# A change to a kernel

A Trainium2 kernel in raw Bass. Each change is traced through the code before it is run; then its result is given, and at the end why.

## The inputs

From the reference program:

~~~python
kernel_name = 'mk_adj_resnorm_d2_adj_r2_af69b3'
_drawn_inputs = setup_inputs
def setup_inputs(seed: int=0):
    np.random.seed(seed)
    _w = jnp.asarray
    def _rec_inputs():
        import jax
        import jax.numpy as jnp
        _gk = jax.random.key(seed)
        x = -0.000929 + 1 * jax.random.normal(jax.random.fold_in(_gk, 1), (8, 2048, 64), jnp.float32)
        _a = jax.random.bernoulli(jax.random.fold_in(_gk, 2), 0.000976562, (8, 2048, 2048))
        _a = jnp.logical_or(_a, jnp.eye(2048, dtype=bool))
        _af = _a.astype(jnp.float32)
        _af = _af * jax.random.uniform(jax.random.fold_in(_gk, 3), (8, 2048, 2048), jnp.float32, 0.05, 1)
        adj = _af
        return (x, adj)
    x, adj = _rec_inputs()
    def _L0_gnn_setup():
        import jax, jax.numpy as jnp
        import numpy as np
        B, N, C, R = (4, 2048, 64, 16)
        EPS = 1e-12
        key = jax.random.key(seed)
        k_x, k_w, k_u = jax.random.split(key, 3)
        x = jax.random.normal(k_x, (B, N, C), dtype=jnp.float32)
        W = jax.random.uniform(k_w, (B, N, N), dtype=jnp.float32)
        U = 0.01 * jax.random.normal(k_u, (N, R), dtype=jnp.float32)
        w_scale = jnp.asarray(1.0, dtype=jnp.float32)
        return {'x': x, 'W': W, 'U': U, 'w_scale': w_scale}
    _L0_gnn_all = _L0_gnn_setup()
    _L0_gnn_in = {k: v for k, v in _L0_gnn_all.items() if k in ('U', 'w_scale')}
    del _L0_gnn_all
    def _L1_gnn_setup():
        import jax, jax.numpy as jnp
        import numpy as np
        key = jax.random.key(seed)
        k1, k2 = jax.random.split(key)
        B, N, D = (16, 1024, 64)
        nodes = jax.random.normal(k1, (B, N, D), dtype=jnp.float32)
        edges = jax.random.uniform(k2, (B, N, N), dtype=jnp.float32)
        return {'nodes': nodes, 'edges': edges}
    _L1_gnn_all = _L1_gnn_setup()
    _L1_gnn_in = {k: v for k, v in _L1_gnn_all.items() if k in ()}
    del _L1_gnn_all
    return {'x': x, 'adj': adj, 'L0_gnn_U': _L0_gnn_in['U'], 'L0_gnn_w_scale': _L0_gnn_in['w_scale']}
def setup_inputs(seed=0):
    import zlib
    import numpy as np
    out = dict(_drawn_inputs(seed))
    spreads = {}
    factors = {'L0_gnn_U': 64.0}
    for name, (base, spread) in spreads.items():
        noise = np.random.default_rng([zlib.crc32(name.encode()), seed]).standard_normal(out[name].shape)
        drawn = base * np.exp(spread * noise) if base else spread * noise
        out[name] = jnp.asarray(drawn.astype(out[name].dtype))
    for name, factor in factors.items():
        out[name] = (out[name] * factor).astype(out[name].dtype)
    return out
~~~

## The kernel

This version passes the check below. Lines that stand in the diff are not repeated here, as marked.

~~~python
from contextlib import ExitStack
import concourse.bass as bass
from concourse import mybir
ALU = mybir.AluOpType
ACT = mybir.ActivationFunctionType
F32 = mybir.dt.float32
BF16 = mybir.dt.bfloat16
AX = mybir.AxisListType
P = 128
B, N, C = 8, 2048, 64
R = 16
NB = N // P
G = 4
NG = NB // G
SW = G * P
EPS_DEG = 1e-12
EPS_LN = 1e-5
TERMS = 8
H, M, L = 0, 1, 2
STAT_PARTS = (H, M, H, M, L, H, L, M)
MOVE_PARTS = (H, H, M, M, H, L, M, L)
# ... lines 22 to 31 stand in the diff
    for _r in range(G):
# ... lines 33 to 38 stand in the diff
            return ctx.enter_context(nc.sbuf_tensor(name, shape, dt))
        def sem(name):
            return ctx.enter_context(nc.semaphore(name))
        w_sb = sb("w_sb", [P, NB, N])
# ... lines 43 to 50 stand in the diff
        pick = sb("pick", [P, 1])
        row_parts = sb("row_parts", [P, NB, NG])
        deg = sb("deg", [P, NB])
        d_sb = sb("d_sb", [P, NB])
        scaled_d = sb("scaled_d", [P, NB])
        w_low = sb("w_low", [P, NB])
        w_up = sb("w_up", [P, NB])
        denom = sb("denom", [P, NB])
        scale_sb = sb("scale_sb", [P, 1])
        minus_half = sb("minus_half", [P, NB])
        mean = sb("mean", [P, 2, G])
        var = sb("var", [P, 2, G])
        rstd = sb("rstd", [P, 2, G])
        acc = [ctx.enter_context(nc.psum_tensor(f"acc{c}", [P, SW], F32)) for c in range(NG)]
        ps_w = [ctx.enter_context(nc.psum_tensor(f"ps_w{i}", [P, SW], F32)) for i in range(2)]
        ps_a = [ctx.enter_context(nc.psum_tensor(f"ps_a{i}", [P, SW], F32)) for i in range(2)]
        x_res = k_sb[:, 0:NB * C].rearrange("p (n c) -> p n c", c=C)
        y_sb = k_sb[:, NB * C:NB * C + SW]
        t_sb = [k_sb[:, NB * C + SW + i * G * C:NB * C + SW + (i + 1) * G * C].rearrange("p (n c) -> p n c", c=C)
                for i in range(2)]
        def in_w(row, cols, dt=F32):
            ap = w_sb[:, row, 0:cols]
            return ap if dt == F32 else ap.bitcast(dt)
        u_nat = in_w(12, NB * R).rearrange("p (n r) -> p n r", r=R)
        u_rest = w_sb[:, 12, 512:512 + NB * R].rearrange("p (n r) -> p n r", r=R)
        u_part = [w_sb[:, 12, 1024 + 128 * i:1024 + 128 * (i + 1)].bitcast(BF16).rearrange("p (n r) -> p n r", r=R)
                  for i in range(3)]
        ident_b = w_sb[:, 12, 1536:1600].bitcast(BF16)
        cat_stat = in_w(13, NB * P // 2, BF16).rearrange("p (n g r) -> p n g r", g=TERMS, r=R)
        cat_move = in_w(14, NB * P // 2, BF16).rearrange("p (n g r) -> p n g r", g=TERMS, r=R)
        move_all = in_w(15, N // 2, BF16)
        small_in = sem("small_in")
        ident_made = sem("ident_made")
        const_made = sem("const_made")
        u_split = sem("u_split")
# ... lines 86 to 93 stand in the diff
        low_summed = sem("low_summed")
        v_ready = sem("v_ready")
        gate_ready = sem("gate_ready")
        wt_ready = sem("wt_ready")
        s_ready = sem("s_ready")
        wt_kept = sem("wt_kept")
        k_ready = sem("k_ready")
        acc0_zero = sem("acc0_zero")
        col_ready = sem("col_ready")
        col_out = sem("col_out")
        col_turned = sem("col_turned")
        deg_step = sem("deg_step")
        d_ready = sem("d_ready")
        z_ready = sem("z_ready")
        used_straight = sem("used_straight")
        kt_ready = sem("kt_ready")
        kt_kept = sem("kt_kept")
        up_summed = sem("up_summed")
        wu_ready = sem("wu_ready")
        wu_kept = sem("wu_kept")
        scratch_free = sem("scratch_free")
        y_ready = sem("y_ready")
        y_out = [sem(f"y_out{i}") for i in (1, 2)]
        yn_ready = [sem(f"yn_ready{i}") for i in (1, 2)]
        ln_step = [sem(f"ln_step{i}") for i in (1, 2)]
        var_ready = [sem(f"var_ready{i}") for i in (1, 2)]
        rstd_ready = [sem(f"rstd_ready{i}") for i in (1, 2)]
        ln_ready = [sem(f"ln_ready{i}") for i in (1, 2)]
        den_step = sem("den_step")
        freed = sem("freed")
        adj_v = adj.rearrange("b (n p) m -> b p n m", p=P)
        x_v = x.rearrange("b (n p) c -> b p n c", p=P)
        out_v = out.rearrange("b (n p) c -> b p n c", p=P)
        def first_col(i, j, r):
            return i * G + r if i == j else j * G
        def k_strip(i, j, r):
            w = (SW - P * r) if i == j else SW
            at = K_AT[(i, j, r)]
            return k_sb[:, at:at + w]
        def turned_cols(i, j, r):
            return (i * G + r + 1, G - 1 - r) if i == j else (j * G, G)
        def k_turned(i, j, r):
            w = turned_cols(i, j, r)[1] * P
            at = K_AT[(i, j, r)] + (P if i == j else 0)
            return k_sb[:, at:at + w]
        def pe_setup(pe):
            pe.wait_ge(u_split, 6 + 2 * TERMS)
            for n in range(2 * NB):
                if n >= 2:
                    pe.wait_ge(u_kept, n - 1)
                cat = (cat_stat if n < NB else cat_move)[:, n % NB, :, :].rearrange("p g r -> p (g r)")
                pe.matmul(ps_w[n % 2][:, 0:P], cat, ident_b, start=True, stop=True).then_inc(u_turned, 1)
            pe.wait_ge(u_kept, 2 * NB)
        def pe_p1_strip(pe, b, s):
            j, i, r = STRIPS[s]
            row = i * G + r
# ... lines 150 to 160 stand in the diff
            if s >= 2:
                pe.wait_ge(wt_kept, b * NS + s - 1)
            for q in range(blocks):
# ... lines 164 to 188 stand in the diff
            return [(j, r % 2, i * G + r, k_strip(i, j, r), (P * r if i == j else 0)) for r in range(G)]
        def turned(i, j):
            if i != j:
                at = K_AT[(i, j, 0)]
                quad = k_sb[:, at:at + G * SW].rearrange("p (r m) -> p r m", r=G)
                return [(i, q % 2, j * G + q, quad[:, :, q * P:(q + 1) * P], 0) for q in range(G)]
            found = []
            for r in range(G - 1):
                for q in range(r + 1, G):
                    at = K_AT[(i, i, r)] + (q - r) * P
                    found.append((i, q % 2, i * G + q, k_sb[:, at:at + P], r * P))
            return found
        def pe_products(pe, products, begun):
            for c, half, m, rhs, at in products:
                width = rhs.shape[-1] * (rhs.shape[1] if len(rhs.shape) == 3 else 1)
                mm = pe.matmul(acc[c][64 * half:64 * half + 64, at:at + width], z_sb[:, m, :], rhs,
                               start=(c, half) not in begun, stop=True, skip_group_check=True,
                               tile_position=(0, 64 * half))
                begun.add((c, half))
            return mm
        def pe_turn(pe, b, t):
            i, j, r = TURNS[t]
            c0, blocks = turned_cols(i, j, r)
            if t >= 2:
                pe.wait_ge(kt_kept, b * NT + t - 1)
            for q in range(blocks):
                m = pe.transpose(ps_a[t % 2][:, q * P:(q + 1) * P], k_turned(i, j, r)[:, q * P:(q + 1) * P], ident[:, :])
            m.then_inc(kt_ready, 1)
            if t >= 2:
                pe.wait_ge(wu_kept, b * NT + t - 1)
            for q in range(blocks):
                m = pe.transpose(ps_w[t % 2][:, q * P:(q + 1) * P], w_sb[:, i * G + r, (c0 + q) * P:(c0 + q + 1) * P],
                                 ident[:, :])
            m.then_inc(wu_ready, 1)
        def pe_yn(pe, b, ln, c):
            pe.wait_ge(y_out[ln], b * NG + c + 1)
            for q in range(G):
                m = pe.matmul(acc[c][:, q * C:(q + 1) * C], y_sb[:, q * P:(q + 1) * P], fold[:, :],
                              start=True, stop=True)
            m.then_inc(yn_ready[ln], 1)
        def pe_p2(pe, b):
            pe.wait_ge(wt_kept, b * NS + NS)
            pe.wait_ge(z_ready, b + 1)
# ... lines 232 to 239 stand in the diff
                if i == j:
                    m.then_inc(y_ready, 1)
            for s, (i, j) in enumerate(SUPERS):
                pe_products(pe, straight(i, j), begun).then_inc(used_straight, 1)
                turns = [t for t in range(NT) if TURNS[t][:2] == (i, j)]
                for t in turns[:2]:
                    pe_turn(pe, b, t)
                if s > 0:
# ... lines 248 to 256 stand in the diff
            return [(c, m % 2, m, w_sb[:, c * G:(c + 1) * G, m * P:(m + 1) * P], 0) for m, c in pairs]
        def pe_w1(pe, b3, b1):
            begun = set()
            strips = list(range(NS)) if b1 is not None else []
            by_j = [[s for s in strips if STRIPS[s][0] == j] for j in range(NG)]
            if b3 is not None:
                pe.wait_ge(wu_kept, b3 * NT + NT)
                for k in range(NG):
                    pe.wait_ge(ln_ready[0], b3 * NG + k + 1)
                    products = p3_products(k)
                    among = by_j[k - 2] if k >= 2 else []
                    share = -(-len(products) // (len(among) + 1))
                    for n in range(len(among) + 1):
                        part = products[n * share:(n + 1) * share]
                        if part:
                            m = pe_products(pe, part, begun)
                            if (n + 1) * share >= len(products):
                                m.then_inc(freed, 1)
                        if n < len(among):
                            pe_p1_strip(pe, b1, among[n])
                m = None
# ... lines 278 to 293 stand in the diff
                if n < NB:
                    dst = u_stat[:, n * P:(n + 1) * P]
                else:
# ... lines 297 to 304 stand in the diff
            j, i, r = STRIPS[s]
            w = ((j + 1) * G - first_col(i, j, r)) * P
            act.wait_ge(v_ready, b * NS + s + 1)
            act.activation(ps_a[s % 2][:, 0:w], ps_a[s % 2][:, 0:w], ACT.Sigmoid).then_inc(gate_ready, 1)
        def act_keep_wt(act, b, s):
            j, i, r = STRIPS[s]
            c0, row = first_col(i, j, r), i * G + r
            blocks = (j + 1) * G - c0
            act.wait_ge(s_ready, b * NS + s + 1)
            act.activation(w_sb[:, c0:c0 + blocks, row * P:(row + 1) * P],
                           ps_w[s % 2][:, 0:blocks * P].rearrange("p (q m) -> p q m", q=blocks),
                           ACT.Copy).then_inc(wt_kept, 1)
        def act_p1(act, b, js):
            for j in js:
                mine = [s for s in range(NS) if STRIPS[s][0] == j]
                act_row_sums(act, b, j)
                act_gate(act, b, mine[0])
                for s in mine:
                    if s + 1 in mine:
                        act_gate(act, b, s + 1)
                    act_keep_wt(act, b, s)
        def act_y_out(act, b, ln, c):
            if ln == 0:
                act.wait_ge(y_ready, b * NG + c + 1)
            else:
                act.wait_ge(freed, b * NG + NG)
            if c > 0:
                act.wait_ge(yn_ready[ln], b * NG + c)
            act.activation(y_sb, acc[c][:, :], ACT.Copy).then_inc(y_out[ln], 1)
        def act_p2(act, b):
            for t, (i, j, r) in enumerate(TURNS):
                act.wait_ge(used_straight, b * len(SUPERS) + SUPERS.index((i, j)) + 1)
# ... lines 337 to 345 stand in the diff
                    act_p1(act, b1, (0, 1))
                for c in range(NG):
                    act_y_out(act, b3, 1, c)
                if b1 is not None:
                    act_p1(act, b1, (2, 3))
            else:
                act_p1(act, b1, range(NG))
        def dve_setup(v):
            v.memset(ones[:, :], 1.0).then_inc(const_made, 1)
            v.memset(pick[:, :], 0.0).then_inc(const_made, 1)
            v.memset(row_parts[:, :, :], 0.0).then_inc(const_made, 1)
            v.memset(w_up[:, :], 0.0).then_inc(const_made, 1)
            v.memset(minus_half[:, :], -0.5).then_inc(const_made, 1)
            v.wait_ge(const_made, 2)
            for g in range(4):
                v.memset(pick[32 * g:32 * g + 1, :], 1.0).then_inc(const_made, 1)
            v.wait_ge(ident_made, 2)
            v.wait_ge(small_in, 32)
            v.tensor_copy(ident_b, ident[:, :]).then_inc(u_split, 1)
            v.tensor_tensor(fold[:, :], ident[:, 0:C], ident[:, C:P], ALU.add).then_inc(const_made, 1)
            v.tensor_copy(u_part[H], u_nat).then_inc(u_split, 1)
            v.wait_ge(u_split, 2)
            v.tensor_tensor(u_rest, u_nat, u_part[H], ALU.subtract).then_inc(u_split, 1)
            v.wait_ge(u_split, 3)
            v.tensor_copy(u_part[M], u_rest).then_inc(u_split, 1)
            v.wait_ge(u_split, 4)
            v.tensor_tensor(u_nat, u_rest, u_part[M], ALU.subtract).then_inc(u_split, 1)
            v.wait_ge(u_split, 5)
            v.tensor_copy(u_part[L], u_nat).then_inc(u_split, 1)
            v.wait_ge(u_split, 6)
# ... lines 376 to 406 stand in the diff
            v.wait_ge(deg_step, b * 8 + 5)
            v.tensor_tensor(deg[:, :], deg[:, :], denom[:, :], ALU.add).then_inc(deg_step, 1)
            v.wait_ge(deg_step, b * 8 + 6)
            v.tensor_scalar(deg[:, :], deg[:, :], EPS_DEG, None, ALU.max).then_inc(deg_step, 1)
            v.wait_ge(d_ready, b + 1)
            v.wait_ge(z_in, b * 16 + 16)
            v.tensor_scalar(scaled_d[:, :], d_sb[:, :], scale_sb[:, 0:1], None, ALU.mult).then_inc(deg_step, 1)
            v.tensor_tensor(z_sb[:, :, :], z_sb[:, :, :], d_sb[:, :].unsqueeze(2).to_broadcast([P, NB, C]),
                            ALU.mult).then_inc(z_ready, 1)
        def dve_p2(v, b):
            for t, (i, j, r) in enumerate(TURNS):
                c0, blocks = turned_cols(i, j, r)
                row = i * G + r
                if j == NG - 1 and i < NG - 1:
                    v.tensor_reduce(w_up[:, row:row + 1], w_sb[:, row, (i + 1) * SW:N], AX.X,
                                    ALU.add).then_inc(up_summed, 1)
# ... lines 423 to 429 stand in the diff
            return ap.unsqueeze(2).to_broadcast([P, G, C])
        LN_STEPS = (7, 10)
        def dve_ln_center(v, b, ln, c):
            t, mu, sq = t_sb[c % 2], mean[:, c % 2, :], acc[c][:, G * C:2 * G * C].rearrange("p (n c) -> p n c", c=C)
            yn = acc[c][:, 0:G * C].rearrange("p (n c) -> p n c", c=C)
            step = ln_step[ln]
            done = (b * NG + c) * LN_STEPS[ln]
            v.wait_ge(yn_ready[ln], b * NG + c + 1)
            if ln == 0:
                v.tensor_tensor(t, yn, wide(scaled_d[:, c * G:(c + 1) * G]), ALU.mult).then_inc(step, 1)
                if c == 0:
                    v.wait_ge(xres_in, b * 16 + 16)
                v.wait_ge(step, done + 1)
                v.tensor_tensor(t, t, chunk(x_res, c), ALU.add).then_inc(step, 1)
                done = done + 2
            else:
                v.tensor_tensor(t, yn, chunk(z_sb, c), ALU.add).then_inc(step, 1)
                v.wait_ge(step, done + 1)
                v.tensor_tensor(t, t, wide(denom[:, c * G:(c + 1) * G]), ALU.mult).then_inc(step, 1)
                v.wait_ge(step, done + 2)
                v.tensor_scalar(sq, t, 0.0, None, ALU.max).then_inc(step, 1)
                v.wait_ge(step, done + 3)
                v.scalar_tensor_tensor(out=t, in0=t, scalar=0.0, in1=sq, op0=ALU.min, op1=ALU.add).then_inc(step, 1)
                v.wait_ge(step, done + 4)
                v.tensor_tensor(t, t, chunk(z_sb, c), ALU.add).then_inc(step, 1)
                done = done + 5
            v.wait_ge(step, done)
            v.tensor_reduce(mu, t, AX.X, ALU.add).then_inc(step, 1)
            v.wait_ge(step, done + 1)
            v.tensor_scalar(mu, mu, 1.0 / C, None, ALU.mult).then_inc(step, 1)
            v.wait_ge(step, done + 2)
            v.tensor_tensor(t, t, wide(mu), ALU.subtract).then_inc(step, 1)
            v.wait_ge(step, done + 3)
            v.tensor_tensor(sq, t, t, ALU.mult).then_inc(step, 1)
            v.wait_ge(step, done + 4)
            v.tensor_reduce(var[:, c % 2, :], sq, AX.X, ALU.add).then_inc(step, 1)
            v.wait_ge(step, done + 5)
            v.tensor_scalar(var[:, c % 2, :], var[:, c % 2, :], 1.0 / C, EPS_LN, ALU.mult, ALU.add)\
             .then_inc(var_ready[ln], 1)
            if ln == 1 and c == 0:
                v.memset(acc[0][:, :], 0.0).then_inc(acc0_zero, 1)
        def dve_ln_scale(v, b, ln, c):
# ... lines 472 to 485 stand in the diff
            v.wait_ge(den_step, b * 2 + 1)
# ... lines 487 to 509 stand in the diff
            g.affine_select(ident[:, :], ident[:, :], pattern=[[1, P]], compare_op=ALU.is_equal, fill=0.0,
                            base=0, channel_multiplier=-1).then_inc(ident_made, 1)
        def pool_d(g, b):
            g.wait_ge(deg_step, b * 8 + 7)
            g.tensor_tensor(d_sb[:, :], deg[:, :], minus_half[:, :], ALU.pow).then_inc(d_ready, 1)
        def pool_rstd(g, b, ln):
            for c in range(NG):
                g.wait_ge(var_ready[ln], b * NG + c + 1)
                if c >= 2:
                    g.wait_ge(ln_ready[ln], b * NG + c - 1)
# ... lines 520 to 558 stand in the diff
        @block.tensor
        def _(pe):
            pe_setup(pe)
            pe.wait_ge(const_made, 10)
            pe.wait_ge(ident_made, 2)
            pe_w1(pe, None, 0)
            pe_p2(pe, 0)
            with pe.Fori(0, B - 1, 1) as b:
                pe_w1(pe, b, b + 1)
                pe_p2(pe, b + 1)
            pe_w1(pe, B - 1, None)
        @block.scalar
        def _(act):
            act_setup(act)
            act_w1(act, None, 0)
            act_p2(act, 0)
            with act.Fori(0, B - 1, 1) as b:
                act_w1(act, b, b + 1)
                act_p2(act, b + 1)
            act_w1(act, B - 1, None)
        @block.vector
        def _(v):
# ... lines 581 to 591 stand in the diff
            pool_setup(g)
            pool_d(g, 0)
            pool_rstd(g, 0, 0)
            with g.Fori(0, B - 1, 1) as b:
                pool_rstd(g, b, 1)
                pool_d(g, b + 1)
                pool_rstd(g, b + 1, 0)
            pool_rstd(g, B - 1, 1)
        @block.sync
        def _(sp):
            sp.dma_start(u_nat, u.rearrange("(n p) r -> p n r", p=P)).then_inc(small_in, 16)
            sp.dma_start(scale_sb[:, :], w_scale.to_broadcast([P, 1])).then_inc(small_in, 16)
            sp_w1(sp, None, 0)
            sp_p2(sp, 0)
            with sp.Fori(0, B - 1, 1) as b:
                sp_w1(sp, b, b + 1)
# ... lines 608 to 613 stand in the diff
    from concourse import mybir as _mybir
    from concourse.bass_utils import run_bass_kernel_spmd as _run
    nc = _bacc.Bacc("TRN2", target_bir_lowering=False, num_devices=1)
    arrays, args = {}, []
    for name in ("x", "adj", "L0_gnn_U", "L0_gnn_w_scale"):
        a = _np.ascontiguousarray(inputs[name])
        if name == "L0_gnn_w_scale":
            a = a.reshape(1, 1)
        arrays[f"in_{name}"] = a
        args.append(nc.dram_tensor(f"in_{name}", a.shape, _mybir.dt.from_np(a.dtype), kind="ExternalInput").ap())
    args.append(nc.dram_tensor("out_x", (B, N, C), F32, kind="ExternalOutput").ap())
    args.append(nc.dram_tensor("u_scratch", (P, N), BF16, kind="Internal").ap())
    build(nc, *args)
    r = _run(nc, [arrays], core_ids=[0])
    return r.results[0]["out_x"]
~~~

## The check

Each version is built for the chip and then run in the instruction-level simulator with its race detector on. The run must end, and the outputs must be finite and agree with the reference within bounds. A version can fail by a data race, a semaphore race, a deadlock, NaN or inf, wrong values, a read of memory that it has not written, or a refusal by the build. The simulator fills memory that was never written with NaN and refuses most reads of bytes that still belong to an earlier tile.

## Change 1, to the kernel above

~~~diff
--- before.py
+++ after.py
@@ -22,10 +22,22 @@
 STRIPS = [(j, i, r) for j in range(NG) for i in range(j + 1) for r in range(G)]
 NS = len(STRIPS)
 STRIP_NO = {s: n for n, s in enumerate(STRIPS)}
+SUMS_AFTER = {}
+for _j in range(NG):
+    for _i in range(_j + 1):
+        _s = STRIP_NO[(_j, _i, G - 1)] + 2
+        if _j == 0:
+            _s = STRIP_NO[(2, 0, 2)]
+        if _j == 1:
+            _s = STRIP_NO[(2, 0, 3)] + 2 * _i
+        if _j == NG - 1 == _i:
+            continue
+        SUMS_AFTER.setdefault(_s, []).append((_i, _j))
+DEGREES_AFTER = [STRIP_NO[(2, 2, 1)], STRIP_NO[(2, 2, 3)], STRIP_NO[(3, 1, 0)]]
 SUPERS = [(i, j) for i in range(NG) for j in reversed(range(i, NG))]
 TURNS = [(i, j, r) for i, j in SUPERS for r in range(G) if not (i == j and r == G - 1)]
 NT = len(TURNS)
-TURN_NO = {s: n for n, s in enumerate(TURNS)}
+LAST_TURN = {(i, j): n for n, (i, j, r) in enumerate(TURNS)}
 K_AT = {}
 _at = 0
 for _i, _j in SUPERS:
@@ -33,6 +45,7 @@
         K_AT[(_i, _j, _r)] = _at
         _at += SW if _i != _j else SW - P * _r
 K_COLS = _at
+COL_OUTS = 2 * (NG - 1) + 1
 def build(nc, x, adj, u, w_scale, out, u_scratch):
     with ExitStack() as ctx:
         def sb(name, shape, dt=F32):
@@ -43,8 +56,8 @@
         k_sb = sb("k_sb", [P, K_COLS])
         z_sb = sb("z_sb", [P, NB, C])
         u_stat = sb("u_stat", [P, N], BF16)
-        u_move = sb("u_move", [P, SW], BF16)
-        colsum_sb = sb("colsum_sb", [P, SW // 2])
+        colsum_sb = sb("colsum_sb", [P, SW])
+        u_move = [colsum_sb[:, i * SW // 2:(i + 1) * SW // 2].bitcast(BF16) for i in range(2)]
         ident = sb("ident", [P, P])
         fold = sb("fold", [P, C])
         ones = sb("ones", [P, 32])
@@ -86,8 +99,9 @@
         u_turned = sem("u_turned")
         u_kept = sem("u_kept")
         u_stored = sem("u_stored")
-        w_in = [sem(f"w_in{j}") for j in range(NG)]
-        move_in = sem("move_in")
+        w_row = [sem(f"w_row{n}") for n in range(NB)]
+        w_col = {(i, j): sem(f"w_col{i}{j}") for j in range(NG) for i in range(j)}
+        move_in = [sem(f"move_in{i}") for i in range(2)]
         z_in = sem("z_in")
         xres_in = sem("xres_in")
         out_stored = sem("out_stored")
@@ -150,11 +164,11 @@
             c0 = first_col(i, j, r)
             blocks = (j + 1) * G - c0
             if (i, r) == (0, 0):
-                pe.wait_ge(move_in, b * 16 * NG + 16 * (j + 1))
+                pe.wait_ge(move_in[j % 2], b * 32 + 16 * (j // 2 + 1))
             if s >= 2:
                 pe.wait_ge(k_ready, b * NS + s - 1)
             off = (c0 - j * G) * P
-            pe.matmul(ps_a[s % 2][:, 0:blocks * P], u_stat[:, row * P:(row + 1) * P], u_move[:, off:SW],
+            pe.matmul(ps_a[s % 2][:, 0:blocks * P], u_stat[:, row * P:(row + 1) * P], u_move[j % 2][:, off:SW],
                       start=True, stop=True).then_inc(v_ready, 1)
             if (i, r) == (0, 0):
                 pe.wait_ge(low_summed, b * NB + (j + 1) * G)
@@ -164,25 +178,29 @@
                 t = pe.transpose(ps_w[s % 2][:, q * P:(q + 1) * P],
                                  w_sb[:, c0 + q, row * P:(row + 1) * P], ident[:, :])
             t.then_inc(wt_ready, 1)
-        def pe_colsum(pe, b3, b, j):
-            pe.wait_ge(k_ready, b * NS + STRIP_NO[(j, j, G - 1)] + 1)
-            if j == 0:
-                pe.wait_ge(acc0_zero, b + 1)
-            elif b3 is not None:
-                pe.wait_ge(var_ready[1], b3 * NG + j + 1)
-            for i in range(j + 1):
-                for r in range(G if i < j else G - 1):
-                    rhs = k_strip(i, j, r) if i < j else k_turned(i, j, r)
-                    c = 0 if i < j else (r + 1) * P
-                    m = pe.matmul(acc[j][32 * r:32 * r + 32, c:SW], ones[:, :], rhs,
-                                  start=(i == 0 and j > 0), stop=True, skip_group_check=True,
-                                  tile_position=(0, 32 * r))
-            m.then_inc(col_ready, 1)
+        def pe_colsum(pe, b3, b, i, j):
+            rows = G if i < j else G - 1
+            pe.wait_ge(k_ready, b * NS + STRIP_NO[(j, i, rows - 1)] + 1)
+            if i == 0:
+                if j == 0:
+                    pe.wait_ge(acc0_zero, b + 1)
+                elif b3 is not None:
+                    pe.wait_ge(var_ready[1], b3 * NG + j + 1)
+            for r in range(rows):
+                rhs = k_strip(i, j, r) if i < j else k_turned(i, j, r)
+                c = 0 if i < j else (r + 1) * P
+                m = pe.matmul(acc[j][32 * r:32 * r + 32, c:SW], ones[:, :], rhs,
+                              start=(i == 0 and j > 0), stop=True, skip_group_check=True,
+                              tile_position=(0, 32 * r))
+            if i == j:
+                m.then_inc(col_ready, 1)
         def pe_colturn(pe, b, j):
-            for h in range(2):
-                pe.wait_ge(col_out, b * 2 * NG + 2 * j + h + 1)
-                for q in range(2):
-                    m = pe.matmul(acc[j][:, 2 * h + q:2 * h + q + 1], colsum_sb[:, q * P:(q + 1) * P], pick[:, :],
+            parts = 2 if j < NG - 1 else 1
+            for h in range(parts):
+                pe.wait_ge(col_out, b * COL_OUTS + 2 * j + h + 1)
+                for q in range(G // parts):
+                    at = h * (G // parts) + q
+                    m = pe.matmul(acc[j][:, at:at + 1], colsum_sb[:, q * P:(q + 1) * P], pick[:, :],
                                   start=True, stop=True)
                 m.then_inc(col_turned, 1)
         def straight(i, j):
@@ -232,8 +250,7 @@
             begun = set()
             def finish(s):
                 i, j = SUPERS[s]
-                last = [t for t in range(NT) if TURNS[t][:2] == (i, j)][-1]
-                pe.wait_ge(kt_kept, b * NT + last + 1)
+                pe.wait_ge(kt_kept, b * NT + LAST_TURN[(i, j)] + 1)
                 m = pe_products(pe, turned(i, j), begun)
                 if s == 0:
                     m.then_inc(scratch_free, 1)
@@ -248,9 +265,10 @@
                     finish(s - 1)
                 for t in turns[2:]:
                     pe_turn(pe, b, t)
+                if s > 0 and SUPERS[s - 1] == (i - 1, i - 1):
+                    pe_yn(pe, b, 0, i - 1)
             finish(len(SUPERS) - 1)
-            for c in range(NG):
-                pe_yn(pe, b, 0, c)
+            pe_yn(pe, b, 0, NG - 1)
         def p3_products(k):
             pairs = [(m, c) for c in range(k + 1) for m in range(k * G, (k + 1) * G)]
             pairs += [(m, k) for m in range(k * G)]
@@ -278,16 +296,15 @@
                 for c in range(NG):
                     pe_yn(pe, b3, 1, c)
             if b1 is not None:
-                for j in range(NG):
-                    if b3 is None or j >= 2:
-                        for s in by_j[j]:
-                            pe_p1_strip(pe, b1, s)
-                    if j == 2:
-                        for k in range(3):
-                            pe_colsum(pe, b3, b1, k)
-                            pe_colturn(pe, b1, k)
-                pe_colsum(pe, b3, b1, 3)
-                pe_colturn(pe, b1, 3)
+                for s in range(0 if b3 is None else STRIP_NO[(2, 0, 0)], NS):
+                    pe_p1_strip(pe, b1, s)
+                    if s >= STRIP_NO[(2, 0, 2)]:
+                        for i, j in SUMS_AFTER.get(s, ()):
+                            pe_colsum(pe, b3, b1, i, j)
+                            if i == j:
+                                pe_colturn(pe, b1, j)
+                pe_colsum(pe, b3, b1, NG - 1, NG - 1)
+                pe_colturn(pe, b1, NG - 1)
         def act_setup(act):
             for n in range(2 * NB):
                 act.wait_ge(u_turned, n + 1)
@@ -297,8 +314,8 @@
                     dst = move_all[:, (n - NB) * P:(n - NB + 1) * P]
                 act.activation(dst, ps_w[n % 2][:, 0:P], ACT.Copy).then_inc(u_kept, 1)
         def act_row_sums(act, b, j):
-            act.wait_ge(w_in[j], b * (16 if j == 0 else 32) + (16 if j == 0 else 32))
             for n in range(j * G, (j + 1) * G):
+                act.wait_ge(w_row[n], b * 16 + 16)
                 row = w_sb[:, n, 0:(j + 1) * SW]
                 act.activation(row, row, ACT.Copy, accum_out=w_low[:, n:n + 1]).then_inc(low_summed, 1)
         def act_gate(act, b, s):
@@ -337,9 +354,11 @@
                 act.wait_ge(kt_ready, b * NT + t + 1)
                 w = turned_cols(i, j, r)[1] * P
                 act.activation(k_turned(i, j, r), ps_a[t % 2][:, 0:w], ACT.Copy).then_inc(kt_kept, 1)
-            act.wait_ge(scratch_free, b + 1)
-            for c in range(NG):
-                act_y_out(act, b, 0, c)
+                if i > 0 and j == NG - 1 and r == 1:
+                    if i == 1:
+                        act.wait_ge(scratch_free, b + 1)
+                    act_y_out(act, b, 0, i - 1)
+            act_y_out(act, b, 0, NG - 1)
         def act_w1(act, b3, b1):
             if b3 is not None:
                 if b1 is not None:
@@ -376,31 +395,34 @@
             for g in range(TERMS):
                 v.tensor_copy(cat_stat[:, :, g, :], u_part[STAT_PARTS[g]]).then_inc(u_split, 1)
                 v.tensor_copy(cat_move[:, :, g, :], u_part[MOVE_PARTS[g]]).then_inc(u_split, 1)
-        def dve_p1_strip(v, b, s):
+        def dve_s_strip(v, b, s):
             j, i, r = STRIPS[s]
             c0, row = first_col(i, j, r), i * G + r
             blocks = (j + 1) * G - c0
+            if i < j and r == 0:
+                v.wait_ge(w_col[(i, j)], b * 16 + 16)
+            v.wait_ge(wt_ready, b * NS + s + 1)
+            v.tensor_tensor(k_strip(i, j, r), w_sb[:, row, c0 * P:(c0 + blocks) * P], ps_w[s % 2][:, 0:blocks * P],
+                            ALU.add).then_inc(s_ready, 1)
+        def dve_k_strip(v, b, s):
+            j, i, r = STRIPS[s]
             dst = k_strip(i, j, r)
-            v.wait_ge(wt_ready, b * NS + s + 1)
-            v.tensor_tensor(dst, w_sb[:, row, c0 * P:(c0 + blocks) * P], ps_w[s % 2][:, 0:blocks * P],
-                            ALU.add).then_inc(s_ready, 1)
             v.wait_ge(s_ready, b * NS + s + 1)
             v.wait_ge(gate_ready, b * NS + s + 1)
-            v.scalar_tensor_tensor(out=dst, in0=dst, scalar=0.5, in1=ps_a[s % 2][:, 0:blocks * P],
+            v.scalar_tensor_tensor(out=dst, in0=dst, scalar=0.5, in1=ps_a[s % 2][:, 0:dst.shape[-1]],
                                    op0=ALU.mult, op1=ALU.mult,
-                                   accum_out=row_parts[:, row, j:j + 1]).then_inc(k_ready, 1)
-        def dve_degrees(v, b, js):
-            for j in js:
-                for h in range(2):
-                    if h == 0:
-                        v.wait_ge(col_ready, b * NG + j + 1)
-                        if j > 0:
-                            v.wait_ge(col_turned, b * 2 * NG + 2 * j)
-                    else:
-                        v.wait_ge(col_turned, b * 2 * NG + 2 * j + 1)
-                    v.tensor_copy(colsum_sb[:, :], acc[j][:, h * SW // 2:(h + 1) * SW // 2]).then_inc(col_out, 1)
-                v.wait_ge(col_turned, b * 2 * NG + 2 * j + 2)
-                v.tensor_copy(deg[:, j * G:(j + 1) * G], acc[j][:, 0:G]).then_inc(deg_step, 1)
+                                   accum_out=row_parts[:, i * G + r, j:j + 1]).then_inc(k_ready, 1)
+        def dve_degrees(v, b, j):
+            parts = 2 if j < NG - 1 else 1
+            for h in range(parts):
+                if h == 0:
+                    v.wait_ge(col_ready, b * NG + j + 1)
+                if h > 0 or j > 0:
+                    v.wait_ge(col_turned, b * COL_OUTS + 2 * j + h)
+                w = SW // parts
+                v.tensor_copy(colsum_sb[:, 0:w], acc[j][:, h * w:(h + 1) * w]).then_inc(col_out, 1)
+            v.wait_ge(col_turned, b * COL_OUTS + 2 * j + parts)
+            v.tensor_copy(deg[:, j * G:(j + 1) * G], acc[j][:, 0:G]).then_inc(deg_step, 1)
         def dve_z(v, b):
             v.wait_ge(k_ready, b * NS + NS)
             v.tensor_reduce(denom[:, :], row_parts[:, :, :], AX.X, ALU.add).then_inc(deg_step, 1)
@@ -423,7 +445,14 @@
                     v.wait_ge(up_summed, b * (NB - G + 1) + row + 1)
                 v.wait_ge(wu_ready, b * NT + t + 1)
                 v.tensor_copy(w_sb[:, row, c0 * P:(c0 + blocks) * P], ps_w[t % 2][:, 0:blocks * P]).then_inc(wu_kept, 1)
+                if i > 0 and t == LAST_TURN[(i, NG - 1)]:
+                    dve_ln_center(v, b, 0, i - 1)
+                if 0 < i < NG - 1 and t == LAST_TURN[(i, NG - 1)] + 2:
+                    dve_ln_scale(v, b, 0, i - 1)
             v.tensor_tensor(denom[:, :], w_low[:, :], w_up[:, :], ALU.add).then_inc(up_summed, 1)
+            dve_ln_scale(v, b, 0, NG - 2)
+            dve_ln_center(v, b, 0, NG - 1)
+            dve_ln_scale(v, b, 0, NG - 1)
         def chunk(ap, c):
             return ap[:, c * G:(c + 1) * G, :]
         def wide(ap):
@@ -472,14 +501,14 @@
             v.wait_ge(rstd_ready[ln], b * NG + c + 1)
             dst = chunk(z_sb if ln == 0 else x_res, c)
             v.tensor_tensor(dst, t_sb[c % 2], wide(rstd[:, c % 2, :]), ALU.mult).then_inc(ln_ready[ln], 1)
-        def dve_ln(v, b, ln):
+        def dve_ln2(v, b):
             for c in range(NG):
                 if c >= 2:
-                    dve_ln_scale(v, b, ln, c - 2)
-                    v.wait_ge(ln_ready[ln], b * NG + c - 1)
-                dve_ln_center(v, b, ln, c)
-            dve_ln_scale(v, b, ln, NG - 2)
-            dve_ln_scale(v, b, ln, NG - 1)
+                    dve_ln_scale(v, b, 1, c - 2)
+                    v.wait_ge(ln_ready[1], b * NG + c - 1)
+                dve_ln_center(v, b, 1, c)
+            dve_ln_scale(v, b, 1, NG - 2)
+            dve_ln_scale(v, b, 1, NG - 1)
         def dve_denominator(v, b):
             v.wait_ge(up_summed, b * (NB - G + 1) + NB - G + 1)
             v.tensor_scalar(denom[:, :], denom[:, :], 1.0, None, ALU.add).then_inc(den_step, 1)
@@ -487,23 +516,27 @@
             v.reciprocal(denom[:, :], denom[:, :]).then_inc(den_step, 1)
             v.wait_ge(den_step, b * 2 + 2)
         def dve_w1(v, b3, b1):
-            if b1 is not None and b3 is not None:
-                for s in range(STRIP_NO[(2, 0, 0)]):
-                    dve_p1_strip(v, b1, s)
-            if b3 is not None:
+            if b3 is None:
+                v.memset(acc[0][:, :], 0.0).then_inc(acc0_zero, 1)
+            if b1 is None:
                 dve_denominator(v, b3)
-                dve_ln(v, b3, 1)
-            if b1 is not None:
-                if b3 is None:
-                    v.memset(acc[0][:, :], 0.0).then_inc(acc0_zero, 1)
-                for s in range(0 if b3 is None else STRIP_NO[(2, 0, 0)], NS):
-                    if s == STRIP_NO[(3, 0, 0)]:
-                        dve_degrees(v, b1, (0, 1, 2))
-                        if b3 is not None:
-                            v.wait_ge(out_stored, b3 * 16 + 16)
-                    dve_p1_strip(v, b1, s)
-                dve_degrees(v, b1, (3,))
-                dve_z(v, b1)
+                dve_ln2(v, b3)
+                return
+            for s in range(NS):
+                if s == STRIP_NO[(2, 0, 0)] and b3 is not None:
+                    dve_denominator(v, b3)
+                    dve_ln2(v, b3)
+                if s == STRIP_NO[(3, 0, 0)] and b3 is not None:
+                    v.wait_ge(out_stored, b3 * 16 + 16)
+                dve_s_strip(v, b1, s)
+                if s > 0:
+                    dve_k_strip(v, b1, s - 1)
+                for j in range(NG - 1):
+                    if s == DEGREES_AFTER[j]:
+                        dve_degrees(v, b1, j)
+            dve_k_strip(v, b1, NS - 1)
+            dve_degrees(v, b1, NG - 1)
+            dve_z(v, b1)
         def pool_setup(g):
             g.memset(ident[:, :], 1.0).then_inc(ident_made, 1)
             g.wait_ge(ident_made, 1)
@@ -520,39 +553,44 @@
                 g.tensor_tensor(rstd[:, c % 2, :], var[:, c % 2, :], minus_half[:, 0:G],
                                 ALU.pow).then_inc(rstd_ready[ln], 1)
         def sp_w(sp, b, j):
-            sp.dma_start(w_sb[:, j * G:(j + 1) * G, 0:(j + 1) * SW],
-                         adj_v[b, :, j * G:(j + 1) * G, 0:(j + 1) * SW]).then_inc(w_in[j], 16)
-            if j > 0:
-                sp.dma_start(w_sb[:, 0:j * G, j * SW:(j + 1) * SW],
-                             adj_v[b, :, 0:j * G, j * SW:(j + 1) * SW]).then_inc(w_in[j], 16)
+            for n in range(j * G, (j + 1) * G):
+                sp.dma_start(w_sb[:, n, 0:(j + 1) * SW], adj_v[b, :, n, 0:(j + 1) * SW]).then_inc(w_row[n], 16)
+            for i in range(j):
+                sp.dma_start(w_sb[:, i * G:(i + 1) * G, j * SW:(j + 1) * SW],
+                             adj_v[b, :, i * G:(i + 1) * G, j * SW:(j + 1) * SW]).then_inc(w_col[(i, j)], 16)
         def sp_move(sp, b, j):
-            if j > 0:
-                sp.wait_ge(v_ready, b * NS + STRIP_NO[(j, 0, 0)])
-            sp.dma_start(u_move[:, :], u_scratch[:, j * SW:(j + 1) * SW]).then_inc(move_in, 16)
+            sp.dma_start(u_move[j % 2], u_scratch[:, j * SW:(j + 1) * SW]).then_inc(move_in[j % 2], 16)
         def sp_w1(sp, b3, b1):
             if b3 is None:
-                for j in range(NG - 1):
+                for j in range(2):
                     sp_w(sp, b1, j)
                 sp.wait_ge(u_kept, 2 * NB)
                 sp.dma_start(u_scratch[:, :], move_all).then_inc(u_stored, 16)
                 sp.wait_ge(u_stored, 16)
-                sp_w(sp, b1, NG - 1)
+                for j in range(2):
+                    sp_move(sp, b1, j)
+                sp_w(sp, b1, 2)
+                for j in range(2, NG):
+                    sp.wait_ge(v_ready, STRIP_NO[(j - 1, 0, 0)])
+                    sp_move(sp, b1, j)
+                sp_w(sp, b1, 3)
                 sp.dma_start(z_sb[:, :, :], x_v[b1, :, :, :]).then_inc(z_in, 16)
+                return
+            if b1 is not None:
                 for j in range(NG):
-                    sp_move(sp, b1, j)
-                return
-            for j in range(NG):
-                if b1 is not None:
                     sp.wait_ge(freed, b3 * NG + j + 1)
                     sp_w(sp, b1, j)
-                    if j >= 1:
-                        sp_move(sp, b1, j - 1)
+                    if j >= 2:
+                        sp.wait_ge(v_ready, b1 * NS + STRIP_NO[(j - 1, 0, 0)])
+                        sp_move(sp, b1, j)
             sp.wait_ge(ln_ready[1], b3 * NG + NG)
             sp.dma_start(out_v[b3, :, :, :], x_res).then_inc(out_stored, 16)
             if b1 is not None:
                 sp.dma_start(z_sb[:, :, :], x_v[b1, :, :, :]).then_inc(z_in, 16)
-                sp_move(sp, b1, NG - 1)
         def sp_p2(sp, b):
+            sp.wait_ge(col_turned, b * COL_OUTS + COL_OUTS)
+            for j in range(2):
+                sp_move(sp, b, j)
             sp.wait_ge(scratch_free, b + 1)
             sp.dma_start(x_res, x_v[b, :, :, :]).then_inc(xres_in, 16)
         block = ctx.enter_context(nc.Block())
@@ -581,11 +619,9 @@
             dve_setup(v)
             dve_w1(v, None, 0)
             dve_p2(v, 0)
-            dve_ln(v, 0, 0)
             with v.Fori(0, B - 1, 1) as b:
                 dve_w1(v, b, b + 1)
                 dve_p2(v, b + 1)
-                dve_ln(v, b + 1, 0)
             dve_w1(v, B - 1, None)
         @block.gpsimd
         def _(g):
@@ -608,6 +644,8 @@
                 sp_p2(sp, b + 1)
             sp_w1(sp, B - 1, None)
             sp.wait_ge(out_stored, 16 * B)
+            for i in range(2):
+                sp.wait_ge(move_in[i], 32 * B + 16)
 def kernel(**inputs):
     import numpy as _np
     import concourse.bacc as _bacc
~~~

### Trace

1. The diff, hunk by hunk.
- Constants: adds `SUMS_AFTER`, `DEGREES_AFTER`, `LAST_TURN` and `COL_OUTS` = 7.
- Buffers: `colsum_sb` grows to [128, 512] fp32; `u_move` becomes two bf16 views of its halves.
- Semaphores: `w_row` (16), `w_col` (6) and two `move_in` replace `w_in` and one `move_in`.
- PE strip: new `move_in[j % 2]` count, `u_move[j % 2]`.
- `pe_colsum`: one (i, j) per call; `pe_colturn`: two parts for j < 3, one for j = 3.
- `pe_p2`, `act_p2`, `dve_p2`: first layernorm woven between turns.
- `pe_w1`: column sums and turns after chosen strips.
- `act_row_sums`: a wait per row.
- DVE: strip work split into `dve_s_strip` and `dve_k_strip`; `dve_degrees` takes one j.
- `dve_w1`: a software-pipelined strip loop, with degrees after chosen strips.
- SP: row and column loads, moves two ahead, next batch's moves in `sp_p2`, final waits on `move_in`.

2. Strip numbers. `STRIPS` runs j, then i, then r with G = 4. So j = 0 holds 0 to 3, j = 1 holds 4 to 11, j = 2 holds 12 to 23 and j = 3 holds 24 to 39; NS = 40. Then `STRIP_NO[(2, 0, 2)]` = 14 and `STRIP_NO[(2, 0, 3)]` = 15. `SUMS_AFTER` becomes 14: (0,0); 15: (0,1); 17: (1,1), (0,2); 21: (1,2); 25: (2,2); 29: (0,3); 33: (1,3); 37: (2,3). `DEGREES_AFTER` is (2,2,1) = 12 + 8 + 1 = 21, (2,2,3) = 23, and (3,1,0) = 24 + 4 = 28. All keys exist, so no build-time lookup fails.

3. Do the two `u_move` halves get their data in batch 0? SP moves j = 0 and 1 after `u_stored` reaches 16. It moves j = 2 after `v_ready` >= 4, meaning strips 0 to 3 have read half 0, and j = 3 after `v_ready` >= 12, meaning strips 4 to 11 have read half 1. PE waits `b * 32 + 16 * (j // 2 + 1)`: 16, 16, 32, 32. The second DMA on each semaphore is issued only after PE passed the first count, so no two in flight share it. The end wait is 32 * 8 + 16, and the increments are 16 at the start plus 32 per batch. This closes.

4. Does the batch-0 weight load clobber setup scratch in rows 12 to 15? `sp_w(sp, b1, 3)` follows `sp.wait_ge(v_ready, STRIP_NO[(j - 1, 0, 0)])`, that is 4 and then 12. PE strips come after `pe_setup`, and `u_stored` was already waited for, so the last readers of that scratch have finished. Rows 0 to 11 do not overlap it. Closed by those waits.

5. Do split strips on DVE starve PE? PE strip s needs `k_ready` >= s - 1, the result of strip s - 2. DVE runs `dve_s_strip(s-1)`, `dve_k_strip(s-2)`, then `dve_s_strip(s)`. For s = 2: S(0), S(1), K(0), so `k_ready` = 1 is reached before S(2) waits `wt_ready` >= 3. `wt_kept` >= s - 1 is ACT's keep of strip s - 2, which needs only `s_ready`. ACT gates s + 1 before keeping s, and PE issues the `v_ready` matmul of s + 1 before its `wt_kept` wait, so no cycle arises. S(s) reads `w_sb` rows i*G + r: off-diagonal columns are covered by `w_col`, diagonal ones by `wt_ready` through `low_summed`. The strips alone run.

6. Does the first column sum start? After `pe_p1_strip(pe, b1, 14)`, PE calls `pe_colsum(pe, None, 0, 0, 0)`. It has rows = 3 and waits `k_ready` >= 3, long since met. `acc0_zero` >= 1 comes from the memset that DVE issues first in `dve_w1`. Three matmuls run and the last gives `col_ready` = 1. Nothing blocks here.

7. What follows at once on the same queue? For (0,0), `if i == j: pe_colturn(pe, b1, j)` runs. With parts = 2 and h = 0 it executes `pe.wait_ge(col_out, b * COL_OUTS + 2 * j + h + 1)`, that is `col_out` >= 1. The only increment of `col_out` is the copy in `dve_degrees`: `v.tensor_copy(colsum_sb[:, 0:w], ...).then_inc(col_out, 1)`.
So when does DVE reach `dve_degrees(v, 0, 0)`? In `dve_w1` it is called only under `if s == DEGREES_AFTER[j]`, with `DEGREES_AFTER[0]` = 21, after `dve_s_strip(v, 0, 21)` and `dve_k_strip(v, 0, 20)`.

8. Can DVE reach 21 while PE stands at that wait? PE has issued strips 0 to 14, so `wt_ready` stops at 15. DVE completes S(14) with `wt_ready` >= 15 and K(13). At s = 15 it executes `v.wait_ge(wt_ready, b * NS + s + 1)`, that is `wt_ready` >= 16. That increment is the last transpose of PE strip 15, which stands behind PE's `col_out` >= 1 wait. PE waits on DVE's copy; DVE waits on PE's strip 15. The Trainium architecture page says each engine has its own instruction stream and they synchronise only through semaphores; nothing on either stream can pass its own wait to break the cycle.

9. Could another increment release either side? ACT touches neither `col_out` nor `wt_ready`. It finishes the gate of strip 14 and the keep of strip 14, then waits for `v_ready` >= 16, which is also behind PE. In its own order the gate of strip 15 precedes the keep of 14, so it stops there. SP in batch 0 has passed `v_ready` 12 and goes on to the loads and `sp_p2`, where it waits `col_turned` >= 7. Pool waits `deg_step`. All five streams are stopped, and the result is certain on every schedule, in the first batch.

10. Were it only j = 0? For j = 1 the turn comes after PE strip 17 while the copy comes after DVE strip 23. For j = 2 it is 25 against 28. Each repeats the cycle, so the mismatch is in the constants and not in one slip.

11. Remaining places, briefly. The degree copies for j < 3 write `colsum_sb[:, 0:256]`, the same bytes as `u_move[0]`. `DEGREES_AFTER[0]` = 21 lies before strips 22 and 23, whose v matmuls read `u_move[0]`. With only `col_ready` >= 1 and `wt_ready` >= 22 waited for, that copy would not be ordered behind those reads. The deadlock prevents it from executing: no degree copy ever runs.
Before strip 15 no unordered pair appears: `acc[0]` is zeroed before the sums, `ps_a` and `ps_w` alternate under `k_ready` and `wt_kept`, and the first layernorm weaving lies in phase 2, which is never reached.

12. Weighing. The circular wait of steps 7 and 8 is met first and on every schedule: PE holds at `col_out` >= 1 after strip 14, and DVE holds at `wt_ready` >= 16. The `u_move[0]` overwrite is second and sits behind it. The forecast is that the run stops in batch 0 with the engines waiting on each other.

Verdict before the run: it deadlocks (chance of passing: 3 in 100).

### Result

The version deadlocked.

~~~text
DeadlockException: Deadlock detected!
simulate(): machine quiescent with 58 timeline(s) still parked — deadlock:
  core 0 I-2185: parked on SemWait { wait: SyncWait { sync_type: semaphore, id: 135, ant_name: Some("v_ready"), wait_mode: sem_ge_imm, wait_value: Some(16), wait_reg: None }, receive_overhead_ns: 8 }
  core 0 I-219: parked on SemWait { wait: SyncWait { sync_type: semaphore, id: 143, ant_name: Some("col_out"), wait_mode: sem_ge_imm, wait_value: Some(1), wait_reg: None }, receive_overhead_ns: 29 }
[cut]
~~~

## Trying a fix

Steps 7 to 9 found it: `col_out` 1 is the tensor queue's first turn, and `v_ready` 16 is the scalar queue's gate for strip 15. The rest is cut. Turns must follow the strips named by `DEGREES_AFTER`; its first entry also needs step 11's correction.

~~~diff
--- before.py
+++ after.py
@@ -34,5 +34,5 @@
             continue
         SUMS_AFTER.setdefault(_s, []).append((_i, _j))
-DEGREES_AFTER = [STRIP_NO[(2, 2, 1)], STRIP_NO[(2, 2, 3)], STRIP_NO[(3, 1, 0)]]
+DEGREES_AFTER = [STRIP_NO[(2, 2, 3)], STRIP_NO[(2, 2, 3)], STRIP_NO[(3, 1, 0)]]
 SUPERS = [(i, j) for i in range(NG) for j in reversed(range(i, NG))]
 TURNS = [(i, j, r) for i, j in SUPERS for r in range(G) if not (i == j and r == G - 1)]
@@ -302,6 +302,7 @@
                         for i, j in SUMS_AFTER.get(s, ()):
                             pe_colsum(pe, b3, b1, i, j)
-                            if i == j:
-                                pe_colturn(pe, b1, j)
+                    for j in range(NG - 1):
+                        if s == DEGREES_AFTER[j]:
+                            pe_colturn(pe, b1, j)
                 pe_colsum(pe, b3, b1, NG - 1, NG - 1)
                 pe_colturn(pe, b1, NG - 1)
~~~

Turns now follow PE strips 23, 23 and 28, the strips after which DVE copies, and the sums precede them at 14, 17 and 25. `wt_ready` >= 24 puts the last read of `u_move[0]` before the first copy. The `col_out` and `col_turned` counts stay at 7 a batch. The main risk is a race or wait in the interwoven first layernorm, which has not yet run; its orders appear to close. Chance of passing: 85 in 100.

The patched version failed with a data race.

~~~text
RaceCondition: Single-core race (core 0)
WRITE(w_low) without proper synchronization with prior op READ(w_low) which is DVE instruction #204, but this WRITE is only synchronized with DVE instructions through #195.
Prior Instruction I-3394 : DVE TensorTensor out=[dt.float32@denom_set:[[16, 128], [1, 16]]] in=[dt.float32@w_low_set:[[16, 128], [1, 16]], dt.float32@w_up_set:[[16, 128], [1, 16]]] op=AluOpType.add  update:S[up_summed]++1
Current Instruction I-2426 : ACT Activation wait:S[w_row0]>=R[Activation_tmp_2423] out=[dt.float32@w_sb_set:[[32768, 128], [1, 512]], dt.float32@w_low_set:[[16, 128], [1, 1]]] in=[dt.float32@w_sb_set:[[32768, 128], [1, 512]], 0, 1, 0] func=ActivationFunctionType.Copy  update:S[low_summed]++1
~~~

### A second try, on top of the first

The deadlock is gone; a second fault that it hid shows. DVE #204 is the `denom` add reading `w_low`, after the last turn copy, #195, and the eight operations of `dve_ln_center(v, b, 0, 2)`. I-2426 is ACT's next-batch row sum writing `w_low`. Its chain is `w_row0`, `freed`, then PE's waits for all `wu_kept` and the first `ln_ready[0]`; these reach #195 only. The change moved the centers ahead of the add and the first scale into the turns, so `ln_ready[0]` no longer covers the add. ACT must wait for the thirteenth `up_summed` of the previous batch, `b3 * (NB - G + 1) + NB - G + 1`, before any row sum. This keeps the weave; moving the add after center 2 earlier would still need it before the last turn copy.

~~~diff
--- before.py
+++ after.py
@@ -363,4 +363,5 @@
         def act_w1(act, b3, b1):
             if b3 is not None:
+                act.wait_ge(up_summed, b3 * (NB - G + 1) + NB - G + 1)
                 if b1 is not None:
                     act_p1(act, b1, (0, 1))
~~~

The count is twelve reductions and one add per batch, the same one that `dve_denominator` waits for. The add needs nothing from ACT's next batch: center 2 before it needs only `yn_ready`, whose `y_out` ACT has already given, so no cycle arises. Later `up_summed` increments follow the counted ones on DVE. The other operations after #195 are layernorm ones, guarded by `ln_ready`. A further hidden race in the loop remains the risk. Chance of passing: 85 in 100.

The patched version passed the check.

The first rerun confirms that the circular wait is gone; the second shows the `w_low` race closed. The patched version was not run on a chip. The patch cures both faults. It delays the first degree copy from strip 21 to 23, a hunk no run tested alone, and holds ACT's next row sums behind the add. "ACT must wait" is too strong: the add could precede the last turn copy. "needs only `yn_ready`" omits the `ln_step` waits. "The centers" that moved ahead of the add are those of chunks 0 to 2; `dve_ln_center(v, b, 0, NG - 1)` still follows it.

## Why change 1 failed

The rule comes from the code: a wait that halts an in-order stream must be met by work that needs nothing issued later on that stream. In the starting kernel DVE reached the degrees after strip 23, and PE's turns came after that strip too, so DVE needed no later strip. A chip would hang too, since its engines order each other only by semaphores, as the Trainium architecture page states; not run.

The second fault has its own rule: a semaphore orders only the work issued before its increment, so an operation moved past that increment loses the protection it gave. In the starting kernel the add stood ahead of the whole first layernorm. The semaphore that released the next batch's row loads therefore also said that `w_low` had been read.

The trace in hindsight. The forecast was right for the version as given. Steps 7 and 8 decided it, and they hold.

Step 9 is false where it says ACT "finishes the gate of strip 14 and the keep of strip 14". `act_p1` calls `act_gate(act, b, s + 1)` before `act_keep_wt(act, b, s)`, so the last finished keep is that of strip 13; the same step's later sentence gives the right order.

The second fault of step 11, a copy into `colsum_sb[:, 0:256]` before strips 22 and 23 read `u_move[0]`, is not in the patched version: its first copy follows `wt_ready` >= 24, after those reads. No run shows that overwrite.

Step 11 set the first layernorm weaving aside as never reached. The race on `w_low` lay there, and showed once the deadlock was gone.

To carry over. When one engine's work is moved to a chosen iteration and its partner's to another, write both iteration numbers side by side and check that the waiting engine has already issued everything the other needs to reach its increment. When work is moved ahead of an older operation, check which later accesses relied on its semaphore to know that the older operation was done.
